# A change to a kernel

A Trainium2 kernel in raw Bass. Each change is traced through the code before it is run; then its result is given, and at the end why.

## The inputs

From the reference program:

~~~python
kernel_name = 'mk_xattn_ffn_d2_seqx_r4_e7d21c'
~~~

The reference program's inputs, by name, type and shape:

~~~text
x: float32 [4, 1024, 256]
ctx_1024: float32 [4, 154, 256]
mask_Bx1x1xS2_ik0: int32 [4, 1, 1, 154]
L0_xattn_W: float32 [256, 512]
L0_xattn_b: float32 [256]
L0_ffn_Wg: float32 [8, 256]
L0_ffn_W1: float32 [8, 512, 256]
L0_ffn_W2: float32 [8, 256, 512]
L0_ffn_W3: float32 [8, 512, 256]
L1_xattn_W_out: float32 [256, 256]
L1_ffn_w_gate: float32 [768, 256]
L1_ffn_w_up: float32 [768, 256]
L1_ffn_w_down: float32 [256, 768]
~~~

## The kernel

This version passes the check below. Parts that the changes do not touch are left out, as marked.

~~~python
from contextlib import ExitStack
import numpy as np
import concourse.bass as bass
from concourse import mybir
F32 = mybir.dt.float32
F32R = mybir.dt.float32r
BF16 = mybir.dt.bfloat16
F16 = mybir.dt.float16
I32 = mybir.dt.int32
U32 = mybir.dt.uint32
I16 = mybir.dt.int16
U16 = mybir.dt.uint16
# ... lines 13 to 15 left out
P = 128
B, L, D = 4, 1024, 256
N = B * L
NT = N // P
BT = L // P
DC = D // P
S2 = 154
SR = S2 - P
E, CAP, H = 8, 512, 512
# ... lines 25 to 29 left out
HI = 768
HIC = HI // P
DIGITS = 15
QB = 32
EPS = 1e-5
STEP = 4
NS = NT // STEP
PAIRS = HIC // 2
FT = NS * PAIRS
TB = STEP * P
FW = 2 * TB
UP = (NS - 1, NS - 2) + tuple(range(NS - 2))
KEPT = NS - 2
SPILL = 6
# ... lines 44 to 54 left out
    expert, pair = p % E, 4 * (p // E % 4) + p // 32
# ... lines 56 to 93 left out
        self.eng, self.sem, self.n = eng, sem, 0
    def step(self, ins):
        ins.then_inc(self.sem, 1)
        self.n += 1
    def wait(self):
        self.eng.wait_ge(self.sem, self.n)
    def link(self, ins):
        self.step(ins)
        self.wait()
# ... lines 103 to 135 left out
def row_variance(dve, ch, stats, var, tmp):
    ch.step(dve.tensor_tensor(tmp, stats[:, :, 1], stats[:, :, 4], ALU.subtract))
    ch.link(dve.tensor_tensor(var, stats[:, :, 2], stats[:, :, 5], ALU.add))
    ch.step(dve.scalar_tensor_tensor(tmp, tmp, 0.25, tmp, ALU.mult, ALU.mult))
    ch.link(dve.tensor_scalar(var, var, 1.0 / D, EPS, ALU.mult, ALU.add))
    ch.link(dve.tensor_tensor(var, var, tmp, ALU.add))
def row_rstd(dve, ch, root, var, rstd, tmp):
    ch.link(dve.reciprocal(rstd, root))
    ch.link(dve.scalar_tensor_tensor(tmp, rstd, -0.5, rstd, ALU.mult, ALU.mult))
    ch.link(dve.tensor_tensor(tmp, tmp, var, ALU.mult))
    ch.link(dve.scalar_tensor_tensor(rstd, tmp, 1.5, rstd, ALU.add, ALU.mult))
# ... lines 147 to 163 left out
    for _ in range(3):
# ... lines 165 to 167 left out
def build(nc, a, out):
    with ExitStack() as ctx:
        def sem(name):
            return ctx.enter_context(nc.semaphore(name))
        def sb(stack, name, shape, dt=F32):
            return stack.enter_context(nc.sbuf_tensor(name, shape, dt))
        bank = [ctx.enter_context(nc.psum_tensor(f"bank{i}", [P, 1024], F32)) for i in range(4)]
        x3_dram = nc.dram_tensor("x3_dram", (N, D), F32, kind="Internal").ap()
        x2_dram = nc.dram_tensor("x2_dram", (N, D), F32, kind="Internal").ap()
        xs_dram = nc.dram_tensor("xs_dram", (KEPT, P, 2 * DC * STEP * P), F32R, kind="Internal").ap()
        p_dram = nc.dram_tensor("p_dram", (SPILL, P, 2 * STEP * P), F32, kind="Internal").ap()
        row_dram = nc.dram_tensor("row_dram", (N, ROW), F32, kind="Internal").ap()
        def tiles(dram):
            return dram.rearrange("(t p) d -> p t d", p=P)
# ... lines 182 to 184 left out
        stats = sb(ctx, "stats", [P, NT, 6])
        mean = sb(ctx, "mean", [P, NT])
        rstd = sb(ctx, "rstd", [P, NT])
        var = sb(ctx, "var", [P, NT])
        root = sb(ctx, "root", [P, NT])
        tmp = sb(ctx, "tmp", [P, NT])
# ... lines 191 to 194 left out
        peak = sb(ctx, "peak", [P, NS + 5 * FT + 2])
        amax, am1 = sb(ctx, "amax", [P, 2]), sb(ctx, "am1", [1, 2])
        qs = sb(ctx, "qs", [P, 16])
        xr = sb(ctx, "xr", [P, NT, D])
        resid = ctx.enter_context(ExitStack())
        PR, G, GH, MW, SW = HEADS // 2, 4, 4, 32, 64
        NKB, NKH = GH, 6
        K0, Kr0 = sb(resid, "K0", [P, PR, 2, P], F32R), sb(resid, "Kr0", [P, G, 2, P], F32R)
# ... lines 203 to 243 left out
        sg = sb(l0, "sg", [P, 2 * P])
        shift = sb(l0, "shift", [P, NT])
# ... lines 246 to 253 stand in the diff
            b_bc, bias = sb(st, "b_bc", [P, D]), sb(st, "bias", [P, B, D])
            ctxT, csum = sb(st, "ctxT", [P, B, DC, S2]), sb(st, "csum", [P, B, DC])
            summed = wh0[:].rearrange("p m w -> p (m w)")[:, 0:B * DC * S2].rearrange("p (b c s) -> p b c s", b=B, c=DC)
            xT = [sb(st, f"xT{i}", [P, STEP, DC, P]) for i in range(RING)]
# ... lines 258 to 262 left out
            product = [bank[2][:, 0:512], bank[2][:, 512:1024], bank[3][:, 0:512]]
            early, dots = bank[3][:, 512:1024], bank[3][:, 512:768]
            gate_sums = bank[3][:, 0:E]
# ... lines 266 to 272 stand in the diff
                sem("s_" + n) for n in "x var root mm x1 st t2 x1T sc".split())
# ... lines 274 to 277 left out
            with nc.Block() as block:
                @block.sync
                def _(sp):
                    def rows(n):
                        t = slice(*x_parts[n])
                        sp.dma_start(xr[:, t, :], tiles(a["x"])[:, t, :]).then_inc(x_in[n], 16)
# ... lines 284 to 290 stand in the diff
                        sp.dma_start(tiles(x2_dram)[:, t, :], x1[:, t, :]).then_inc(x1_out, 16)
# ... lines 292 to 317 left out
                def _(act):
                    act.dma_start(wx1T[:], a["wx1T"].rearrange("(c p) e -> p c e", p=P)).then_inc(w1_in, 16)
                    act.dma_start(wgT[:], a["wgT"].rearrange("(c p) e -> p c e", p=P)).then_inc(w1_in, 16)
# ... lines 321 to 327 stand in the diff
                        t = slice(b * BT, (b + 1) * BT) if b < B else slice(0, NT)
# ... lines 329 to 521 left out
                @block.tensor
# ... lines 523 to 529 stand in the diff
                            for c in range(DC):
                                mm = pe.matmul(product[u % 3][:, k * D:(k + 1) * D], xT[s % RING][:, u % 2 * UT + k, c, :], wx1T[:, c, :],
# ... lines 532 to 597 left out
        e_xT, e_xh, e_xl, e_h, e_gate, e_hT, e_hh, e_hl, e_y, e_yw, e_put, e_wh, e_wl, e_half = (
            sem("e_" + n) for n in "xT xh xl h gate hT hh hl y yw put wh wl half".split())
# ... lines 600 to 825 left out
        with ExitStack() as st:
            se = st.enter_context(ExitStack())
            wi = x1[:].rearrange("p t d -> p (t d)")[:, NW:NW + NW // 2].bitcast(I16)
            QE = NW // QB // E
# ... lines 830 to 842 left out
            QT = 4
# ... lines 844 to 854 left out
            attT = place(14, 2).rearrange("p (c t) -> p c t", c=DC)
# ... lines 856 to 867 left out
# ... lines 868 to 876 stand in the diff
                eng.dma_start(V[b % 2][:], a["vx"][b]).then_inc(v_in[b % 2], 16)
                eng.dma_start(Vr[b % 2][:], a["vr"][b]).then_inc(v_in[b % 2], 16)
# ... lines 879 to 896 stand in the diff
            TB_USES = [("tb", 0, 0), ("mx", 0, 0), ("mx", 0, 1), ("mx", 0, 2), ("mx", 0, 3), ("qt", 0, 0)]
# ... lines 898 to 908 left out
            TURN = {use: (n % 2, n // 2) for n, use in enumerate(TB_USES)}
# ... lines 910 to 912 left out
            pair = bank[0:2]
# ... lines 914 to 918 left out
            def wait_done(eng, *use):
                i, n = TURN[use]
                eng.wait_ge(done[i], n + 1)
            def attention_sync(sp):
                sp.wait_ge(e_yw, YW)
                value_loads(sp, 0)
# ... lines 925 to 934 stand in the diff
# ... lines 935 to 940 left out
# ... lines 941 to 947 stand in the diff
                for t in (K[1], Kr[1]):
                    pool.memset(t[:].bitcast(F32), 0.0).then_inc(k_set, 1)
            def attention_gpsimd(pool):
                def split(s):
                    pool.wait_ge(q_q, s * QT + QT)
                    if s:
                        wait_full(pool, "qt", s - 1, QT - 1)
                    pool.tensor_copy(qx[:, :, :, 0:HD], q[:]).then_inc(q_qx, 1)
                    pool.tensor_copy(qx[:, :, :, 2 * HD:3 * HD], q[:]).then_inc(q_qx, 1)
                    pool.wait_ge(q_qx, s * 3 + 1)
                    pool.tensor_tensor(qx[:, :, :, HD:2 * HD], q[:], qx[:, :, :, 0:HD].bitcast(F32), ALU.subtract).then_inc(q_qx, 1)
# ... lines 959 to 963 left out
                for s in range(NQ):
                    if s + 2 < NQ:
                        split(s + 2)
            def attention_vector(dve):
# ... lines 968 to 977 stand in the diff
                    dve.wait_ge(f_st, QT)
                    row_variance(dve, ch, stats[:, t, :], var[:, t], tmp[:, t])
# ... lines 980 to 1031 left out
                def added(s):
                    i, n = TURN["wo", s, 0]
# ... lines 1034 to 1039 stand in the diff
                        dve.bn_stats(stats[:, t, :], xr[:, t, :]).then_inc(q_st, 1)
                def final_norms(first, last):
                    t = slice(first * QT, last * QT)
                    dve.wait_ge(q_st, last * QT)
# ... lines 1044 to 1050 stand in the diff
                def largest_normal(s):
# ... lines 1052 to 1055 left out
                def work(kind, s):
# ... lines 1057 to 1071 left out
                    if kind == "wo" and 0 <= s:
# ... lines 1073 to 1078 stand in the diff
                        keys((s + 1) // 2, "remainders")
# ... lines 1080 to 1086 left out
                count = {}
# ... lines 1088 to 1091 left out
            def attention_scalar(act):
# ... lines 1093 to 1120 left out
                def features(s):
                    if s >= 0:
                        i, n = TURN["at", s, 0]
# ... lines 1124 to 1130 stand in the diff
                    act.copy(xnT[:, b, :], pair[i][:]).then_inc(done[i], 1)
# ... lines 1132 to 1139 left out
                def filler(kind, s):
# ... lines 1141 to 1147 left out
                    if kind == "out":
# ... lines 1149 to 1154 stand in the diff
                    if kind == "key" and s % 2 == 1 and s + 1 < NQ:
# ... lines 1156 to 1161 left out
                count = {}
# ... lines 1163 to 1170 left out
            def attention_tensor(pe):
# ... lines 1172 to 1260 left out
                def features(s):
                    if s < 0:
                        return
                    dst, sent = claimed("at", s, 0)
# ... lines 1265 to 1269 left out
                def project(s, half):
                    if s < 0:
# ... lines 1272 to 1288 stand in the diff
                    for c in range(DC):
# ... lines 1290 to 1300 left out
                for g in range(2):
                    for c in range(3):
                        for n in range(DC):
                            at = 2 * HIC * D + n * HI + (g * 3 + c) * P
# ... lines 1305 to 1308 left out
                pe.wait_ge(f_one, 1)
# ... lines 1310 to 1315 stand in the diff
                    i = count[kind, s] = count.get((kind, s), -1) + 1
# ... lines 1317 to 1328 left out
                def kept_running(n):
                    for _ in range(n):
                        pe.matmul(bank[2][:, 0:QN], identr[:], K0[:, 0:2].rearrange("p n o s -> p (n o s)"), start=True, stop=True)
# ... lines 1332 to 1357 left out
            top, top_gq, top_sq = sb(fs, "top", [P, 2]), sb(fs, "top_gq", [P, 1], I16), sb(fs, "top_sq", [P, 1], U16)
# ... lines 1359 to 1365 left out
                xnT = sb(first, "xnT", [P, NS, FW])
                high = sb(first, "high", [P, 16, FW])
            sb(fs, "weights_place", [P, 2 * DC * HI])
            back = sb(fs, "back", [P, 4, FW])
# ... lines 1370 to 1375 left out
            gslot = ([low[:, i, :] for i in range(6)] + [xrf[:, i * FW:(i + 1) * FW] for i in range(8)] +
                     [high[:, i, :] for i in range(10)])
            uslot = ([high[:, 10 + i, :] for i in range(6)] + [uxz[:]] + [xnT[:, i, :] for i in range(8)] +
                     gslot[0:SPILL] + [bank[j][:] for j in range(PAIRS)])
            SENT = FT - PAIRS
            pslot = [back[:, 2, :], back[:, 3, :], back[:, 0, :], back[:, 1, :], uslot[0], uslot[1]] + gslot[SPILL:]
# ... lines 1382 to 1384 left out
            gq = [gring[:, i * TB:(i + 1) * TB].bitcast(I16) for i in range(3)]
            sq = [uring[:, i * TB:(i + 1) * TB].bitcast(U16) for i in range(3)]
            uq = [uring[:, i * TB:(i + 1) * TB].bitcast(I16) for i in range(3)]
# ... lines 1388 to 1410 stand in the diff
                sp.wait_ge(u_mm, 2 * FT)
# ... lines 1412 to 1418 stand in the diff
                    sp.dma_start(x3[i % 2][:].rearrange("p (k d) -> p k d", k=STEP), tiles(x3_dram)[:, t, :]).then_inc(m_x[i % 2], 16)
                sp.wait_ge(k_p2, FT)
# ... lines 1421 to 1429 left out
                for half in range(2):
                    sp.wait_ge(m_y, NS + half)
                    t = slice(DOWN[i] * STEP + 2 * half, DOWN[i] * STEP + 2 * half + 2)
                    sp.dma_start(tiles(out)[:, t, :], y[i % 2][:, half * TB:(half + 1) * TB].rearrange("p (k d) -> p k d", k=2)).then_inc(m_out[i % 2], 16)
                sp.wait_ge(m_out[0], 16 * (NS // 2))
# ... lines 1435 to 1441 stand in the diff
                for s in range(2, NS):
                    pool.wait_ge(u_x, s + 1)
                    pool.tensor_copy(xnT[:, s, :], uxi[s % 2]).then_inc(u_y, 1)
                    pool.wait_ge(u_y, s - 1)
                    pool.wait_ge(u_h, s + 1)
                    pool.tensor_tensor(ux[s % 2][:, 1, :], xnT[:, s, :], ux[s % 2][:, 0, :].bitcast(F32), ALU.subtract).then_inc(u_lp, 1)
# ... lines 1448 to 1457 stand in the diff
                    dve.tensor_reduce(amax[:, 0:cols], peaks, AX.X, ALU.max).then_inc(y_dve, 1)
# ... lines 1459 to 1464 left out
                def remainders(wT, cols, n):
                    dve.wait_ge(u_wh, n)
                    dve.tensor_tensor(uwl[:].rearrange("p (c n) -> p c n", c=DC)[:, :, cols], wT[:, :, cols],
                                      uwh[:].rearrange("p (c n) -> p c n", c=DC)[:, :, cols].bitcast(F32), ALU.subtract).then_inc(u_wl, 1)
                def gate_weights(j):
# ... lines 1470 to 1475 stand in the diff
                def lower(s):
                    dve.wait_ge(u_h, s + 1)
# ... lines 1478 to 1480 left out
                dve.wait_ge(h_am, NS)
                got = spread(0, peak[:, 0:NS], gate_weights)
# ... lines 1483 to 1489 stand in the diff
                lower(1)
# ... lines 1491 to 1508 left out
                def largest_up(r):
                    if r < SENT:
                        dve.wait_ge(u_f, FT + r + 1)
# ... lines 1512 to 1522 stand in the diff
                                             accum_out=peak[:, PK_P + n:PK_P + n + 1]).then_inc(k_p, 1)
                def top_product():
                    dve.wait_ge(k_top, 3)
# ... lines 1526 to 1538 stand in the diff
                dve.wait_ge(u_um, FT)
# ... lines 1540 to 1547 left out
                dve.wait_ge(m_w, 1)
                dve.tensor_tensor(uwl[:], wdownT[:].rearrange("p c d -> p (c d)"), uwh[:].bitcast(F32), ALU.subtract).then_inc(m_w, 1)
# ... lines 1550 to 1557 stand in the diff
                largest_out(FT - 1)
                dve.wait_ge(k_om, FT)
# ... lines 1560 to 1565 left out
                def added_half(half):
                    i, cols = NS - 1, slice(half * TB, (half + 1) * TB)
# ... lines 1568 to 1572 left out
                def added(i):
# ... lines 1574 to 1577 left out
                    dve.scalar_tensor_tensor(y[i % 2], bank[i % 2][:], qs[:, 2:3], x3[i % 2][:], ALU.mult, ALU.add).then_inc(m_y, 1)
# ... lines 1579 to 1585 stand in the diff
                added_half(0)
                added_half(1)
            def ffn_scalar(act):
# ... lines 1589 to 1595 stand in the diff
                        act.wait_ge(u_l, s - 1)
                    else:
                        act.wait_ge(u_lp, s - 3)
                    act.activation(uxi[s % 2], xnT[:, s, :], ACT.Copy, scale=qs[:, 1:2]).then_inc(u_x, 1)
# ... lines 1600 to 1608 stand in the diff
                    for j in range(PAIRS):
                        n = s * PAIRS + j
# ... lines 1611 to 1614 left out
                        if s == NS - 1:
                            cols = slice(j * 2 * P, (j + 1) * 2 * P)
                            act.copy(uwh[:].rearrange("p (c n) -> p c n", c=DC)[:, :, cols], wupT[:, :, cols]).then_inc(u_wh, 1)
# ... lines 1618 to 1623 stand in the diff
                up_out(0)
                act.wait_ge(y_qs, 2)
                gate_integers(0)
# ... lines 1627 to 1633 stand in the diff
                    if n == 0:
                        act.wait_ge(k_top, 1)
# ... lines 1636 to 1642 left out
                for i in range(FT):
                    n = ORDER[i]
# ... lines 1645 to 1665 stand in the diff
                        out_integers(t + 1)
                    out_upper(t)
            def ffn_tensor(pe):
                def spread(i, cols):
                    pe.wait_ge(y_dve, 2 * i + 1)
                    for c in range(cols):
                        mm = pe.transpose(bank[3][0:1, c * P:(c + 1) * P], amax[:, c:c + 1], ident)
# ... lines 1673 to 1698 stand in the diff
                        pe.wait_ge(u_lp, s - 1)
                    product(ux[s % 2], j, LOWER).then_inc(u_mm, 1)
                for r in range(FT):
                    q, j = r // PAIRS, r % PAIRS
# ... lines 1703 to 1723 stand in the diff
                                               w[:, c * D:(c + 1) * D], start=(o is oh and w is uwh and c == 0 and k % 2 == 0),
# ... lines 1725 to 1732 stand in the diff
                        mm.then_inc(m_t, 1)
# ... lines 1734 to 1740 left out
            with nc.Block() as block:
                @block.sync
                def _(sp):
# ... lines 1744 to 1754 left out
                def _(pool):
# ... lines 1756 to 1767 left out
                    gathered(1)
# ... lines 1769 to 1780 stand in the diff
                @block.vector
                def _(dve):
# ... lines 1783 to 1967 left out
~~~

## The check

Each version is built for the chip and then run in the instruction-level simulator with its race detector on. The run must end, and the outputs must be finite and agree with the reference within bounds. A version can fail by a data race, a semaphore race, a deadlock, NaN or inf, wrong values, a read of memory that it has not written, or a refusal by the build. The simulator fills memory that was never written with NaN and refuses most reads of bytes that still belong to an earlier tile.

## Change 1, to the kernel above

~~~diff
--- before.py
+++ after.py
@@ -246,8 +246,9 @@
         grid = sb(l0, "grid", [P, G_END])
         blk16, tri16 = sb(l0, "blk16", [P, P], BF16), sb(l0, "tri16", [P, P], BF16)
         x1_out = sem("x1_out")
+        RING = 4
+        rows_in = [sem(f"rows_in{i}") for i in range(RING)]
         with ExitStack() as st:
-            RING = 4
             wgT = sb(st, "wgT", [P, DC, E])
             wx1T, wx2T = sb(st, "wx1T", [P, DC, D]), sb(st, "wx2T", [P, DC, D])
             wgz = sb(st, "wgz", [P, DC, 56])
@@ -266,7 +267,6 @@
             bias_rows = [bank[1][:, 0:D], bank[0][:, 0:D], bank[0][:, 512:512 + D], early[:, 0:D]]
             x_parts = [(0, STEP), (STEP, BT)] + [(b * BT, (b + 1) * BT) for b in range(1, B)]
             x_in = [sem(f"x_in{n}") for n in range(B + 1)]
-            xT_in = [sem(f"xT_in{i}") for i in range(RING)]
             cst_in, w1_in, ctx0_in, ctx_in, w2_in = (sem(n + "_in") for n in "cst w1 ctx0 ctx w2".split())
             s_dve, s_once, s_sums, s_copy, s_bias, s_csum, s_xb = (sem("s_" + n) for n in "dve once sums copy bias csum xb".split())
             s_x, s_var, s_root, s_mm, s_x1, s_st, s_t2, s_x1T, s_sc = (
@@ -284,7 +284,7 @@
                     def turned_rows(s):
                         if s >= RING:
                             sp.wait_ge(s_mm, 2 * (s - RING) + 2)
-                        sp.dma_start(xT[s % RING][:], a["xT"][s]).then_inc(xT_in[s % RING], 16)
+                        sp.dma_start(xT[s % RING][:], a["xT"][s]).then_inc(rows_in[s % RING], 16)
                     def stored(b):
                         t = slice(b * BT, (b + 1) * BT)
                         sp.wait_ge(s_x1, (b + 1) * BT)
@@ -321,7 +321,7 @@
                     act.dma_start(ctxT[:, 0], a["ctxT"][:, 0]).then_inc(ctx0_in, 16)
                     act.dma_start(wx2T[:], a["wx2T"].rearrange("(c p) e -> p c e", p=P)).then_inc(w2_in, 16)
                     act.dma_start(b_bc[:], a["b"].rearrange("(o d) -> o d", o=1).broadcast_to([P, D])).then_inc(w2_in, 16)
-                    act.dma_start(xT[0][:], a["xT"][0]).then_inc(xT_in[0], 16)
+                    act.dma_start(xT[0][:], a["xT"][0]).then_inc(rows_in[0], 16)
                     act.dma_start(ctxT[:, 1:B], a["ctxT"][:, 1:B]).then_inc(ctx_in, 16)
                     act.preload_act_table(ACT.Sqrt)
                     def rooted(b):
@@ -523,7 +523,7 @@
                 def _(pe):
                     def times_w1(u):
                         s = u // 2
-                        pe.wait_ge(xT_in[s % RING], 16 * (s // RING + 1))
+                        pe.wait_ge(rows_in[s % RING], 16 * (s // RING + 1))
                         if u >= 3:
                             pe.wait_ge(s_x1, UT * (u - 2))
                         for k in range(UT):
@@ -868,9 +868,9 @@
             q = sb(st, "q", [P, QT, HEADS, HD])
             raw = sb(st, "kraw", [P, PR, S2]), sb(st, "kbraw", [P, G, S2])
             v_in = [sem(f"v_in{i}") for i in range(2)]
-            f_in = [sem(f"f_in{s}") for s in range(NQ)]
-            f_first = [sem(f"f_first{t}") for t in range(QT)]
-            q_root = sem("q_root")
+            f_in, x3_out = [sem(f"f_in{s}") for s in range(NQ // 2)], sem("x3_out")
+            EARLIER = 16 * (NS // RING)
+            q_var, q_root, at_half, wo_half, added_half = (sem(n) for n in "q_var q_root at_half wo_half added_half".split())
             FIRST_VAR = 5
             f_st, f_norm, f_cp, f_wt, f_rs, f_one = (sem("f_" + n) for n in "st norm cp wt rs one".split())
             def value_loads(eng, b):
@@ -879,18 +879,18 @@
             PE_WORK = {"m": ("mx", 1), "q": ("qt", 1), "b": ("tb", 2), "a": ("at", -1), "w": ("wo", -1), "W": ("wo2", -1),
                        "M": ("mx", 0), "Q": ("qt", 0), "B": ("tb", 1), "x": ("xt", 0)}
             ACT_WORK = {"q": ("qt", 1), "c": ("tb", 2), "f": ("at", -1), "o": ("out", 0), "k": ("key", 0), "Q": ("qt", 0), "C": ("tb", 1),
-                        "x": ("xt", 0), "W": ("split", 0)}
+                        "x": ("xt", 0), "W": ("split", 0), "S": ("table", 0), "R": ("root", 0)}
             DVE_WORK = {"m": ("mx", 1), "n": ("norm", 0), "y": ("query", 2), "A": ("wo", -1), "v": ("var", -1), "x": ("mask", 0), "r": ("rest", 0),
                         "M": ("mx", 0), "Y": ("query", 0), "Z": ("query", 1), "s": ("stat", 0), "R": ("root", 0),
-                        "H": ("final", 0), "N": ("normal", 0), "P": ("peak", 0)}
+                        "H": ("final", 0), "L": ("last", -1), "E": ("end", 0), "N": ("normal", 0), "P": ("peak", 0)}
             FIRST_PE = ("M", "MMM", "MQMMM", "MM", "M", "QM", "BQ", "", "mm", "mm", "", "", "", "mm", "mm", "mm", "m", "m", "mqm", "mqmqbq")
             LATER_PE = ("mm", "m", "m", "m", "mm", "mm", "m", "am", "", "wWm", "qm", "q", "", "qm", "", "m", "m", "", "b", "q")
             FIRST_ACT = ("", "", "Q", "", "", "", "Q", "ooCQ", "", "", "", "", "", "", "o", "", "", "o", "q", "qqcq")
             LATER_ACT = ("", "", "o", "", "", "", "", "o", "fk", "", "k", "q", "oq", "", "q", "", "", "o", "", "cq")
             FIRST_DVE, SECOND_DVE, LATER_DVE = "sRYssMMMMRMMMnMMMMMMMMZMxmmymmnmmmmmmmmmnmmnm", "ssssmmmmmmmnmmmsmRAmnmrmmymnnv", "mmmmmmmnmmmynmAmmxrmnmmnv"
-            END_PE = ("", "", "x", "x", "", "a", "x", "wW", "x", "x", "x", "x", "x")
-            END_ACT = ("", "", "o", "x", "x", "", "", "f", "xW", "x", "x", "x", "x", "x")
-            LAST_DVE, END_DVE = "HNPnNPNPnANPvnNPn", "NPnHNPAvHNP"
+            END_PE = ("", "", "x", "", "x", "a", "x", "wW", "x", "x", "x", "x", "x")
+            END_ACT = ("", "", "o", "x", "xS", "", "", "f", "xW", "x", "x", "Rx", "x", "x")
+            LAST_DVE, END_DVE = "HNPnNPNPnANPvnNPn", "NPnHNPLENP"
             def by_step(s, first, later, end):
                 table = first if s == 0 else end if s == NQ else later
                 return table + ("",) * (UNITS - len(table))
@@ -925,10 +925,10 @@
                 sp.dma_start(woT[:], a["woT"].rearrange("(c p) e -> p c e", p=P)).then_inc(w_in, 16)
                 sp.wait_ge(e_put, PUT)
                 for t in range(QT):
-                    sp.dma_start(xr[:, t, :], tiles(x2_dram)[:, t, :]).then_inc(f_first[t], 16)
+                    sp.dma_start(xr[:, t, :], tiles(x2_dram)[:, t, :]).then_inc(rows_in[t], 16)
                 for s in range(1, NQ):
                     t = slice(s * QT, (s + 1) * QT)
-                    sp.dma_start(xr[:, t, :], tiles(x2_dram)[:, t, :]).then_inc(f_in[s], 16)
+                    sp.dma_start(xr[:, t, :], tiles(x2_dram)[:, t, :]).then_inc(f_in[s // 2], 16)
                 for b in range(1, B):
                     sp.wait_ge(k_kb, b * NKB)
                     sp.wait_ge(k_lo, b * NKH)
@@ -941,7 +941,9 @@
                 for s in range(NQ):
                     t = slice(s * QT, (s + 1) * QT)
                     wait_done(sp, "wo", s, 0)
-                    sp.dma_start(tiles(x3_dram)[:, t, :], xr[:, t, :]).then_inc(f_in[s], 16)
+                    if s:
+                        sp.wait_ge(x3_out, 16 * s)
+                    sp.dma_start(tiles(x3_dram)[:, t, :], xr[:, t, :]).then_inc(x3_out, 16)
             def attention_clears(pool):
                 pool.memset(qx[:, :, :, MROW + 1:SW].bitcast(F32), 0.0).then_inc(k_set, 1)
                 pool.memset(qb[:, :, :, HD + 1:MW], 0.0).then_inc(k_set, 1)
@@ -968,10 +970,10 @@
                 ch = Chain(dve, f_norm)
                 def statistics(s):
                     if s:
-                        dve.wait_ge(f_in[s], 16)
+                        dve.wait_ge(f_in[s // 2], 32 if s >= 2 else 16)
                     for t in range(s * QT, (s + 1) * QT):
                         if s == 0:
-                            dve.wait_ge(f_first[t], 16)
+                            dve.wait_ge(rows_in[t], EARLIER + 16)
                         dve.bn_stats(stats[:, t, :], xr[:, t, :]).then_inc(f_st, 1)
                 def first_norms():
                     t = slice(0, QT)
@@ -1034,6 +1036,32 @@
                     x = xr[:, s * QT:(s + 1) * QT, :]
                     dve.wait_ge(full[i], n + 1)
                     dve.tensor_tensor(x, x, pair[i][:].rearrange("p (k d) -> p k d", k=QT), ALU.add).then_inc(done[i], 1)
+                def added_last(s):
+                    i, n = TURN["wo", s, 0]
+                    for half in range(2):
+                        t = s * QT + 2 * half
+                        x = xr[:, t:t + 2, :]
+                        if half:
+                            dve.wait_ge(full[i], n + 1)
+                        else:
+                            dve.wait_ge(wo_half, 1)
+                        dve.tensor_tensor(x, x, pair[i][:, half * 2 * D:(half + 1) * 2 * D].rearrange("p (k d) -> p k d", k=2),
+                                          ALU.add).then_inc(done[i] if half else added_half, 1)
+                        if half:
+                            dve.wait_ge(done[i], n + 1)
+                        else:
+                            dve.wait_ge(added_half, 1)
+                        for k in range(2):
+                            dve.bn_stats(stats[:, t + k, :], xr[:, t + k, :]).then_inc(q_st, 1)
+                def last_norms(s):
+                    t = slice(s * QT, (s + 1) * QT)
+                    dve.wait_ge(q_st, (s + 1) * QT)
+                    row_variance(dve, ch, stats[:, t, :], var[:, t], tmp[:, t])
+                    dve.engine_nop().then_inc(q_var, 1)
+                    ch.link(dve.tensor_tensor(mean[:, t], stats[:, t, 1], stats[:, t, 4], ALU.add))
+                    ch.step(dve.tensor_scalar(mean[:, t], mean[:, t], 0.5, None, ALU.mult))
+                    dve.wait_ge(q_root, 2)
+                    row_rstd(dve, ch, root[:, t], var[:, t], rstd[:, t], tmp[:, t])
                 def measured(s):
                     wait_done(dve, "wo", s, 0)
                     for t in range(s * QT, (s + 1) * QT):
@@ -1044,7 +1072,7 @@
                     norm_variance(dve, ch, stats[:, t, :], mean[:, t], var[:, t], tmp[:, t])
                     norm_rsqrt(dve, ch, rstd[:, t], var[:, t], tmp[:, t])
                 def normal(s):
-                    dve.wait_ge(f_in[s], 32 if s else 16)
+                    dve.wait_ge(x3_out, 16 * s + 16)
                     for t in range(s * QT, (s + 1) * QT):
                         dve.tensor_scalar(xr[:, t, :], xr[:, t, :], mean[:, t:t + 1], rstd[:, t:t + 1],
                                           ALU.subtract, ALU.mult).then_inc(h_xn, 1)
@@ -1073,6 +1101,10 @@
                         added(s)
                     if kind == "var" and 0 <= s:
                         measured(s)
+                    if kind == "last":
+                        added_last(s)
+                    if kind == "end":
+                        last_norms(NQ - 1)
                     if kind == "mask" and s % 2 == 0 and s + 2 < NQ:
                         keys(s // 2 + 1, "mask")
                     if kind == "rest" and s % 2 == 1 and s + 1 < NQ:
@@ -1124,7 +1156,13 @@
                         act.wait_ge(full[i], n + 1)
                         if s:
                             wait_full(act, "wo", s - 1, 0)
-                        act.copy(attT.rearrange("p c t -> p (c t)"), pair[i][:]).then_inc(done[i], 1)
+                        if s < NQ - 1:
+                            act.copy(attT.rearrange("p c t -> p (c t)"), pair[i][:]).then_inc(done[i], 1)
+                        else:
+                            for half in range(2):
+                                cols = slice(half * 2 * P, (half + 1) * 2 * P)
+                                act.copy(attT[:, :, cols], pair[i][:].rearrange("p (c t) -> p c t", c=DC)[:, :, cols]).then_inc(
+                                    done[i] if half else at_half, 1)
                 def normal_turned(b):
                     i, n = TURN["xt", b, 0]
                     act.wait_ge(full[i], n + 1)
@@ -1149,6 +1187,12 @@
                         outputs(G * s - 1 + i)
                     if kind == "xt":
                         normal_turned(i)
+                    if kind == "table":
+                        act.preload_act_table(ACT.Sqrt)
+                    if kind == "root":
+                        t = slice((NQ - 1) * QT, NQ * QT)
+                        act.wait_ge(q_var, 1)
+                        act.activation(root[:, t], var[:, t], ACT.Sqrt).then_inc(q_root, 1)
                     if kind == "split":
                         act.wait_ge(f_cp, 2 * DC)
                         act.copy(uwh[:], wgateT[:].rearrange("p c n -> p (c n)")).then_inc(u_wh, 1)
@@ -1272,17 +1316,23 @@
                         return
                     if half == 0:
                         dst, sent = claimed("wo", s, 0)
-                        wait_done(pe, "at", s, 0)
+                        if s < NQ - 1:
+                            wait_done(pe, "at", s, 0)
+                        else:
+                            pe.wait_ge(at_half, 1)
                         pe.wait_ge(w_in, 16)
                     else:
                         i, _ = TURN["wo", s, 0]
                         dst, sent = pair[i], full[i]
+                        wait_done(pe, "at", s, 0)
                     for k in (2 * half, 2 * half + 1):
                         for c in range(DC):
                             mm = pe.matmul(dst[:, k * D:(k + 1) * D], attT[:, c, k * P:(k + 1) * P], woT[:, c, :],
                                            start=(c == 0), stop=(c == DC - 1))
                     if half:
                         mm.then_inc(sent, 1)
+                    elif s == NQ - 1:
+                        mm.then_inc(wo_half, 1)
                 def normal_turn(b):
                     dst, sent = claimed("xt", b, 0)
                     pe.wait_ge(h_xn, (b + 1) * QT)
@@ -1310,6 +1360,9 @@
                 def filler(kind, s):
                     if kind == "xt":
                         count[kind] = count.get(kind, -1) + 1
+                        if count[kind] == NQ - 1:
+                            pe.wait_ge(p_done, NQ * UNITS)
+                            kept_running(16)
                         normal_turn(count[kind])
                     if not 0 <= s < NQ:
                         return
@@ -1388,23 +1441,30 @@
             oi = gq + uq
             UPAT = {UP[r // PAIRS] * PAIRS + r % PAIRS: r for r in range(FT)}
             ORDER = [s * PAIRS + j for s in DOWN for j in range(PAIRS)]
+            GATES_BY_DVE = (3, 7, 11, 15, 19, 23)
             PK_G, PK_U, PK_P = NS, NS + 2 * FT, NS + 3 * FT + 1
             PK_O = NS + 4 * FT + 2
             h_xn, h_am, y_dve, y_pe, y_qs = (sem(n) for n in "h_xn h_am y_dve y_pe y_qs".split())
             u_wh, u_wl, u_x, u_h, u_l, u_lp, u_mm, u_f, u_am, u_um = (sem("u_" + n) for n in "wh wl x h l lp mm f am um".split())
-            u_y = sem("u_y")
-            u_ring = [sem(f"u_ring{s}") for s in range(KEPT)]
-            k_gq, k_sg, k_sq, k_p, k_top, k_uq, k_p2, k_om = (sem("k_" + n) for n in "gq sg sq p top uq p2 om".split())
-            k_home = [sem(f"k_home{n}") for n in range(SPILL)]
+            u_y, u_xf, u_hf = (sem("u_" + n) for n in "y xf hf".split())
+            u_sent, u_back = ([sem(f"u_{n}{i}") for i in range(2)] for n in ("sent", "back"))
+            k_gq, k_gd, k_sg, k_sq, k_p, k_top, k_uq, k_du, k_p2, k_om = (sem("k_" + n) for n in "gq gd sg sq p top uq du p2 om".split())
+            k_away, k_home = ([sem(f"k_{n}{i}") for i in range(2)] for n in ("away", "home"))
             m_w, m_i, m_h, m_l, m_t, m_y = (sem("m_" + n) for n in "w i h l t y".split())
             m_x, m_out = ([sem(f"m_{n}{i}") for i in range(2)] for n in ("x", "out"))
             def ffn_sync(sp):
+                def away(n):
+                    sp.wait_ge(k_p, n + 1)
+                    if n >= 2:
+                        sp.wait_ge(k_away[n % 2], 16 * (n // 2))
+                    sp.dma_start(p_dram[n], gslot[n]).then_inc(k_away[n % 2], 16)
                 for n in range(SPILL):
-                    sp.wait_ge(k_p, n + 1)
-                    sp.dma_start(p_dram[n], gslot[n]).then_inc(k_home[n], 16)
+                    away(n)
                 def home(n):
-                    sp.wait_ge(k_home[n], 16)
-                    sp.dma_start(pslot[n], p_dram[n]).then_inc(k_home[n], 16)
+                    sp.wait_ge(k_away[n % 2], 16 * (n // 2) + 16)
+                    if n >= 2:
+                        sp.wait_ge(k_home[n % 2], 16 * (n // 2))
+                    sp.dma_start(pslot[n], p_dram[n]).then_inc(k_home[n % 2], 16)
                 sp.wait_ge(u_mm, 2 * FT - PAIRS)
                 home(0)
                 home(1)
@@ -1412,7 +1472,7 @@
                 home(2)
                 home(3)
                 for n in (4, 5):
-                    sp.wait_ge(k_uq, ORDER.index(UP[0] * PAIRS + n - 4) + 1)
+                    sp.wait_ge(k_uq, ORDER.index(UP[0] * PAIRS + n - 4))
                     home(n)
                 def load(i):
                     t = slice(DOWN[i] * STEP, (DOWN[i] + 1) * STEP)
@@ -1435,7 +1495,7 @@
                 sp.wait_ge(m_out[1], 16 * (NS // 2 + 1))
             def ffn_gpsimd(pool):
                 def stored(s):
-                    pool.dma_start(xs_dram[s], ux[s % 2][:].rearrange("p a w -> p (a w)")).then_inc(u_ring[s], 16)
+                    pool.dma_start(xs_dram[s], ux[s % 2][:].rearrange("p a w -> p (a w)")).then_inc(u_sent[s % 2], 16)
                 for s in range(2):
                     pool.wait_ge(u_l, s + 1)
                     stored(s)
@@ -1448,10 +1508,17 @@
                     if s < KEPT:
                         pool.wait_ge(u_lp, s - 1)
                         stored(s)
-                for q in range(2, NS):
+                def rows_back(q):
                     pool.wait_ge(u_mm, FT + PAIRS * (q - 2) + PAIRS)
-                    pool.wait_ge(u_ring[UP[q]], 16)
-                    pool.dma_start(ux[1 - q % 2][:].rearrange("p a w -> p (a w)"), xs_dram[UP[q]]).then_inc(u_ring[UP[q]], 16)
+                    pool.wait_ge(u_sent[UP[q] % 2], 16 * (UP[q] // 2) + 16)
+                    pool.dma_start(ux[1 - q % 2][:].rearrange("p a w -> p (a w)"), xs_dram[UP[q]]).then_inc(u_back[q % 2], 16)
+                for n in range(FT):
+                    pool.wait_ge(k_sg, n + 1)
+                    if n >= 2:
+                        pool.wait_ge(k_p, n - 1)
+                    pool.tensor_scalar(sq[n % 3], gslot[n], 65536.0, 1.0, ALU.mult, ALU.mult).then_inc(k_sq, 1)
+                    if n % 3 == 0 and n // 3 + 2 < NS:
+                        rows_back(n // 3 + 2)
             def ffn_vector(dve, ch):
                 def spread(i, peaks, between):
                     cols = peaks.shape[1] if len(peaks.shape) == 3 else 1
@@ -1470,6 +1537,11 @@
                     remainders(wgateT, slice(j * 2 * P, (j + 1) * 2 * P), 1)
                 def up_weights(j):
                     remainders(wupT, slice(j * 2 * P, (j + 1) * 2 * P), 2 + j)
+                def first_integers():
+                    wait_done(dve, "xt", 0, 0)
+                    for c in range(DC):
+                        cols = slice(c * TB, (c + 1) * TB)
+                        dve.tensor_scalar(uxi[0][:, cols], xnT[:, 0, cols], qs[:, 1:2], None, ALU.mult).then_inc((u_xf, u_x)[c], 1)
                 def integers(s):
                     wait_done(dve, "xt", s, 0)
                     dve.tensor_scalar(uxi[s % 2], xnT[:, s, :], qs[:, 1:2], None, ALU.mult).then_inc(u_x, 1)
@@ -1483,7 +1555,7 @@
                 ch.link(dve.tensor_scalar(qs[:, 0:1], got, 1.0 / QMAX, 1e-12, ALU.mult, ALU.max))
                 dve.reciprocal(qs[:, 1:2], qs[:, 0:1]).then_inc(y_qs, 1)
                 dve.wait_ge(y_qs, 1)
-                integers(0)
+                first_integers()
                 integers(1)
                 gate_weights(2)
                 lower(0)
@@ -1512,11 +1584,10 @@
                     else:
                         dve.wait_ge(u_mm, FT + r + 1)
                     largest(PK_U + r, uslot[r], u_um)
-                def rounded(n):
-                    dve.wait_ge(k_sg, n + 1)
-                    if n >= 3:
+                def gate_integers(n):
+                    if n in GATES_BY_DVE:
                         dve.wait_ge(k_p, n - 2)
-                    dve.tensor_scalar(sq[n % 3], gslot[n], 65536.0, 65535.0, ALU.mult, ALU.min).then_inc(k_sq, 1)
+                        dve.tensor_scalar(gq[n % 3], gslot[n], qs[:, 5:6], None, ALU.mult).then_inc(k_gd, 1)
                 def minus_product(n):
                     dve.wait_ge(k_sq, n + 1)
                     dve.tensor_tensor_reduce(gslot[n], gq[n % 3], sq[n % 3], -1.0, 0.0, ALU.mult, ALU.max,
@@ -1526,13 +1597,11 @@
                     ch.link(dve.tensor_scalar(top_sq[:], top[:, 1:2], 65536.0, 65535.0, ALU.mult, ALU.min))
                     ch.step(dve.tensor_tensor(peak[:, PK_P + FT:PK_P + FT + 1], top_gq[:], top_sq[:], ALU.mult))
                 largest_up(0)
-                rounded(0)
                 for n in range(FT):
                     if n + 1 < FT:
                         largest_up(n + 1)
                     minus_product(n)
-                    if n + 1 < FT:
-                        rounded(n + 1)
+                    gate_integers(n + 2)
                     if n == 2:
                         top_product()
                 dve.wait_ge(k_p, FT)
@@ -1550,8 +1619,13 @@
                 def largest_out(i):
                     dve.wait_ge(k_p2, i + 1)
                     largest(PK_O + i, pslot[ORDER[i]], k_om)
+                dve.tensor_scalar(uq[0], uslot[UPAT[ORDER[0]]], qs[:, 10:11], None, ALU.mult).then_inc(k_du, 1)
                 for i in range(FT):
-                    dve.wait_ge(k_uq, i + 1)
+                    if i == 0:
+                        dve.wait_ge(k_du, 1)
+                        dve.wait_ge(k_gq, FT - len(GATES_BY_DVE) + 1)
+                    else:
+                        dve.wait_ge(k_uq, i)
                     dve.tensor_tensor(pslot[ORDER[i]], gq[i % 3], uq[i % 3], ALU.mult).then_inc(k_p2, 1)
                     if i:
                         largest_out(i - 1)
@@ -1579,7 +1653,7 @@
                 for t in range(FT):
                     if t % PAIRS == 2 and t > PAIRS:
                         added(t // PAIRS - 1)
-                    dve.wait_ge(m_h, t + 1)
+                    dve.wait_ge(m_h, t + 2)
                     if t >= 3:
                         dve.wait_ge(m_t, t - 2)
                     dve.tensor_tensor(ol[t % 3][:], oi[t % 6], oh[t % 3][:].bitcast(F32), ALU.subtract).then_inc(m_l, 1)
@@ -1589,7 +1663,7 @@
                 def upper(s):
                     act.wait_ge(u_x, s + 1)
                     if s >= 2:
-                        act.wait_ge(u_ring[s - 2], 16)
+                        act.wait_ge(u_sent[s % 2], 16 * (s // 2))
                     act.copy(ux[s % 2][:, 0, :], uxi[s % 2]).then_inc(u_h, 1)
                 def integers(s):
                     if s < 4:
@@ -1600,9 +1674,12 @@
                 def up_out(r):
                     act.wait_ge(u_mm, FT + r + 1)
                     if r >= SENT - SPILL:
-                        act.wait_ge(k_home[r - SENT + SPILL], 16)
+                        act.wait_ge(k_away[(r - SENT) % 2], 16 * ((r - SENT + SPILL) // 2) + 16)
                     act.copy(uslot[r], bank[r % PAIRS][:]).then_inc(u_f, 1)
-                upper(0)
+                for c in range(DC):
+                    cols = slice(c * TB, (c + 1) * TB)
+                    act.wait_ge((u_xf, u_x)[c], 1)
+                    act.copy(ux[0][:, 0, cols], uxi[0][:, cols]).then_inc((u_hf, u_h)[c], 1)
                 upper(1)
                 act.preload_act_table(ACT.Sigmoid)
                 for s in range(NS):
@@ -1618,6 +1695,8 @@
                     if s + 2 < NS:
                         upper(s + 2)
                 def gate_integers(n):
+                    if n in GATES_BY_DVE:
+                        return
                     if n >= 3:
                         act.wait_ge(k_p, n - 2)
                     act.activation(gq[n % 3], gslot[n], ACT.Copy, scale=qs[:, 5:6]).then_inc(k_gq, 1)
@@ -1627,7 +1706,10 @@
                 for n in range(FT):
                     if n + 1 < FT:
                         gate_integers(n + 1)
-                    act.wait_ge(k_gq, n + 1)
+                    if n in GATES_BY_DVE:
+                        act.wait_ge(k_gd, GATES_BY_DVE.index(n) + 1)
+                    else:
+                        act.wait_ge(k_gq, sum(k not in GATES_BY_DVE for k in range(n + 1)))
                     act.activation(gslot[n], gq[n % 3], ACT.Sigmoid, scale=qs[:, 4:5]).then_inc(k_sg, 1)
                     if n + 1 < SENT:
                         up_out(n + 1)
@@ -1645,21 +1727,27 @@
                     if i >= 3:
                         act.wait_ge(k_p2, i - 2)
                     if n < SPILL:
-                        act.wait_ge(k_home[n], 32)
+                        act.wait_ge(k_home[n % 2], 16 * (n // 2) + 16)
                     act.activation(gq[i % 3], pslot[n], ACT.Copy, scale=qs[:, 11:12]).then_inc(k_gq, 1)
-                    act.activation(uq[i % 3], uslot[UPAT[n]], ACT.Copy, scale=qs[:, 10:11]).then_inc(k_uq, 1)
+                    if i:
+                        act.activation(uq[i % 3], uslot[UPAT[n]], ACT.Copy, scale=qs[:, 10:11]).then_inc(k_uq, 1)
                 def out_integers(t):
                     if t >= 6:
                         act.wait_ge(m_l, t - 5)
                     act.activation(oi[t % 6], pslot[ORDER[t]], ACT.Copy, scale=qs[:, 3:4]).then_inc(m_i, 1)
+                def first_half(m):
+                    cols = slice(m * TB, (m + 1) * TB)
+                    act.activation(oi[0][:, cols], pslot[ORDER[0]][:, cols], ACT.Copy, scale=qs[:, 3:4]).then_inc(m_i, 1)
+                    act.wait_ge(m_i, m + 1)
+                    act.copy(oh[0][:, cols], oi[0][:, cols]).then_inc(m_h, 1)
                 def out_upper(t):
-                    act.wait_ge(m_i, t + 1)
+                    act.wait_ge(m_i, t + 2)
                     if t >= 3:
                         act.wait_ge(m_t, t - 2)
                     act.copy(oh[t % 3][:], oi[t % 6]).then_inc(m_h, 1)
                 act.wait_ge(y_qs, 4)
-                out_integers(0)
-                out_upper(0)
+                first_half(0)
+                first_half(1)
                 out_integers(1)
                 for t in range(1, FT):
                     if t + 1 < FT:
@@ -1673,26 +1761,34 @@
                     mm.then_inc(y_pe, 1)
                     pe.wait_ge(y_dve, 2 * i + 2)
                     pe.matmul(bank[3][:, TB:TB + cols], ones[0:1, :], am1[:, 0:cols], start=True, stop=True).then_inc(y_pe, 1)
-                def product(x, j, parts):
+                def product(x, j, parts, halves=False):
                     for w, part in parts:
                         for m in range(2):
                             cols = j * 2 * P + m * P
                             for c in range(DC):
+                                if halves and c == 1 and m == 0 and part == 0 and w is uwh:
+                                    pe.wait_ge(u_h, 1)
                                 mm = pe.matmul(bank[j][:, m * TB:(m + 1) * TB], w[:, c * HI + cols:c * HI + cols + P],
                                                x[:, part, c * TB:(c + 1) * TB], start=(w is uwh and part == 0 and c == 0),
                                                stop=(part == 1 and c == DC - 1), skip_group_check=True)
                     return mm
+                def kept_warm(n):
+                    for _ in range(n):
+                        pe.matmul(bank[2][:, 0:TB], uwh[:, 0:P], uwh[:, 0:TB], start=True, stop=True)
                 UPPER, LOWER = ((uwh, 0), (uwl, 0)), ((uwh, 1),)
                 spread(0, 1)
+                kept_warm(6)
                 for n in range(FT):
                     s, j = n // PAIRS, n % PAIRS
                     if s == 0:
                         pe.wait_ge(u_wl, j + 1)
                     else:
                         pe.wait_ge(u_f, n - 2)
-                    if j == 0:
+                    if n == 0:
+                        pe.wait_ge(u_hf, 1)
+                    elif j == 0:
                         pe.wait_ge(u_h, s + 1)
-                    product(ux[s % 2], j, UPPER)
+                    product(ux[s % 2], j, UPPER, halves=(n == 0))
                     if j == 0 and s < 2:
                         pe.wait_ge(u_l, s + 1)
                     elif j == 0:
@@ -1703,21 +1799,24 @@
                     if q == 0:
                         pe.wait_ge(u_wl, PAIRS + j + 1)
                     if q >= 2 and j == 0:
-                        pe.wait_ge(u_ring[UP[q]], 32)
+                        pe.wait_ge(u_back[q % 2], 16 * (q // 2))
                     pe.wait_ge(u_f, FT + r - 2)
                     product(ux[1 - q % 2], j, UPPER + LOWER).then_inc(u_mm, 1)
                     if r == 0:
                         spread(1, 2)
                 spread(2, 2)
+                pe.wait_ge(m_w, 2)
+                pe.wait_ge(k_om, FT - 4)
+                kept_warm(28)
                 spread(3, 1)
-                pe.wait_ge(m_w, 2)
+                kept_warm(5)
                 for t in range(FT):
                     i, j = t // PAIRS, t % PAIRS
                     if j == 0 and i >= 2:
                         pe.wait_ge(m_y, i - 1)
-                    pe.wait_ge(m_h, t + 1)
-                    def part(o, ws, k):
-                        for m in range(2):
+                    pe.wait_ge(m_h, t + 2 if t else 1)
+                    def part(o, ws, k, ms=range(2)):
+                        for m in ms:
                             for w in ws:
                                 c = j * 2 + m
                                 mm = pe.matmul(bank[i % 2][:, k * D:(k + 1) * D], o[t % 3][:, m * TB + k * P:m * TB + (k + 1) * P],
@@ -1725,8 +1824,11 @@
                                                stop=(o is ol and c == HIC - 1), skip_group_check=True)
                         return mm
                     if t < FT - 1:
-                        for k in range(STEP):
-                            part(oh, (uwh, uwl), k)
+                        for ms in ((0,), (1,)) if t == 0 else (range(2),):
+                            if t == 0:
+                                pe.wait_ge(m_h, ms[0] + 1)
+                            for k in range(STEP):
+                                part(oh, (uwh, uwl), k, ms)
                         pe.wait_ge(m_l, t + 1)
                         for k in range(STEP):
                             mm = part(ol, (uwh,), k)
@@ -1769,12 +1871,12 @@
                     for e in range(E):
                         if e + 2 < E:
                             gathered(e + 2)
+                        if e == E - 1:
+                            pool.wait_ge(e_y, e + 2)
+                            attention_clears(pool)
                         if e:
                             pool.wait_ge(e_put, e * (16 * CT))
                             pool.sem_inc(e_free, 1)
-                        if e == E - 1:
-                            pool.wait_ge(e_y, e + 2)
-                            attention_clears(pool)
                         scattered(e)
                     attention_gpsimd(pool)
                     ffn_gpsimd(pool)
~~~

### Trace

1. The hunks in order.
   - `xT_in` becomes `rows_in` (4 semaphores) at outer scope.
   - `f_in` is paired, `f_first` is folded into `rows_in`, and `x3_out` is new.
   - New tables add work letters S, R, L and E.
   - `added_last` and `last_norms` are new. `normal` waits `x3_out`.
   - The last `features`/`project` are halved. `kept_running(16)` comes before the last turn.
   - FFN semaphores are paired: `u_sent`, `u_back`, `k_away`, `k_home`.
   - Gpsimd takes `sq`. Vector takes six gate integers and the first `uq`.
   - Integers are split in halves at both ends. `kept_warm` writes `bank[2]`.
   - `attention_clears` moves before the `e_put` wait.

2. Can `rows_in` be met by the wrong load? NS = 32/4 = 8 and RING = 4, so each semaphore gets two xT loads, 32 in all. Load s=4 waits `s_mm` for the use of s=0, which waited 16. The third increment is issued after `e_put`. `EARLIER` = 16*2 = 32, and `rows_in[t] >= 48` needs all three. Closed.

3. `f_in[s // 2]`: s=1 alone increments `f_in[0]`, and the wait is 16. s=2 and 3 share `f_in[1]`; both wait 32, the full total, so a partial fill cannot pass. s=6,7 are the same on `f_in[3]`. This respects the one-semaphore warning the Trainium skill gives on its DMA page, since the full sum of all loads is awaited.

4. `x3_out`: store s waits `16 * s` before issue, so stores are serial. `normal(s)` waits 16s+16: 16 at s=0, 64 at s=3, 128 at s=7. Each is met only by its own store. Closed.

5. The last block, s=7. PE half 0 writes columns 0:512 of `pair[i]`, which is one 2 KiB bank, then `wo_half`. Half 1 writes 512:1024, the other bank, while vector reads the first. No bank conflict. `done[i]` increments only at half 1, so sync and others still see a whole add. Each half's `bn_stats` waits its own add through `added_half` or `done[i]`. The `attT` halves are columns 0:256 and 256:512, matching k=0,1 and k=2,3, with waits on `at_half` and `done`. The later `def added_half(half)` sits inside the FFN function and does not hide the semaphore here.

6. `last_norms`: `row_variance` ends in a link, then the nop increments `q_var`. Scalar does Sqrt and increments `q_root`, awaited at 2. The first count is in left-out lines; `root` work existed already. `row_rstd` links each dependent step, and the unlinked `mean` write is counted by the next link. The letters also balance: N occurs 5 times in `LAST_DVE` and 3 in `END_DVE`, 8 in all; x in `END_PE` is still 8. PE reaches xt 7 only after wo; vector reaches its last N after L and E. No cycle is seen. Table switch S comes after earlier work, and copies need no special table.

7. `kept_running(16)` writes `bank[2]` after `p_done >= NQ * UNITS`, so the readers that count on `p_done` have finished. It reads `identr` and `K0`, both written before. Whether later tiles share their bytes is not printed.

8. First integers: c=0 gives `u_xf`, c=1 gives `u_x`=1, and `integers(1)` gives 2. Scalar copies c=0 (`u_hf`) then c=1 (`u_h`=1). PE order is w, m, c: m=0,c=0 runs after `u_hf`, and c=1 waits `u_h`. Lower(0) waits `u_h >= 1`, and the Trainium skill's TensorE page states that ScalarE is strict FIFO, so the first copy precedes. Closed.

9. Spilling x: `upper(s)` waits `u_sent[s % 2] >= 16*(s//2)`: s=2 gives 16, s=4 gives 32. That also orders stores 0, 2, 4. `rows_back(q)`: UP = 7,6,0,...,5. q=2 waits `u_sent[0]` 16 and q=7 waits `u_sent[1]` 48. `u_back`: q=2 and 3 need 16, q=4 needs 32; the next load waits `u_mm` after PE used the last. Serial.

10. Can Gpsimd hang between `sq` and `rows_back`? At n=3 `rows_back(3)` waits u_mm 24+6=30, so product r=5. That needs `u_f` 27, so up_out(2), called in scalar's loop n=1. Already behind. `sq[n % 3]` reuse waits `k_p` n-1, above the n-2 needed. The operand is SBUF, so legal there. The clamp at 65535 is gone: a sigmoid that rounds to 65536 would depend on the U16 conversion. That needs a gate near 12 or more; the inputs are normalised, and nothing printed shows such gates.

11. Gate integers: set {3,...,23}. Vector makes n+2 after product n, so 3 after product 1 and 23 after product 21. `gq[0]` for n=3 waits `k_p` 1. Scalar waits `k_gd` 1 for n=3, 6 for n=23; for others the running count of `k_gq` ends at 18. No wait looks forward.

12. `k_away`/`k_home`: n=0..5 in pairs of 16, 32, 48, each issued after its predecessor of the same parity. r=15 maps to n=0; (15-21)%2 = 0. Agreed.

13. First `uq` on vector: the i=0 product waits `k_du` 1 and `k_gq` 18+1=19; i>=1 waits `k_uq` i. `home(4)` waits `ORDER.index(...)`, consistent with one fewer increment unless that block is first, when the wait is zero. `DOWN` is not printed, so this stays open. The `qs[:, 10:11]` write is also left out.

14. Output: `m_i` and `m_h` are 1,2 at t=0 and t+2 after; all waits agree. With halves, m=0 starts at k=0 and k=2, one per bank, and m=1 accumulates with c=1. Correct zero regions.

15. `kept_warm(6)` reads `uwh` after `y_dve` 2. `gate_weights`, handed to the spread as `between`, waits `u_wh`; its place is hidden. `kept_warm(28)` overwrites `bank[2]`, holding uslot[23], after `k_om >= 20`, so 20 products are consumed; `DOWN` decides the rest.

16. `attention_clears` at e=7 now precedes the seventh `e_free`. It waits `e_y >= 9`. A hang would need that `e_y` count to wait on the seventh `e_free` increment, which now follows the clears; those lines are left out. The clears touch what was already cleared before scatter 7.

17. No printed line gives a certain fault. The riskiest access is the `bank[2]` write of `kept_warm(28)`, closed by `pe.wait_ge(k_om, FT - 4)` unless s=5 comes last in `DOWN`. The moved clear is next. The forecast is a pass, with the hidden `DOWN`, `e_free` and shared bytes as the remaining doubt.

Verdict before the run: it passes the check (chance of passing: 64 in 100).

### Result

The version read memory that it had not written, or went out of bounds.

~~~text
RuntimeError: Attempt to read data for sbuf tensor K0 (id: 22) accessed memory that's potentially conflicting with
  - uwh (line 173, 
~~~

## Trying a fix

The message refuses a read of `K0` because its bytes now potentially conflict with `uwh`. Line 173 is the `return` of the helper `sb`, so it locates neither allocation; the rest is cut. Scalar's "W" filler writes all of `uwh` in `END_ACT[8]`, after its third "x". Turns alternate between two slots, so by PE's eighth turn this copy has likely run. There the added `kept_running(16)` still reads `K0[:, 0:2]`, although attention's use of the keys is over. That call sets the fault off. A repair must keep sixteen matmuls but take operands alive at that point. `uwh` is such a tile once `u_wh` is 1, and `kept_warm` already multiplies it by itself. Changing only this call leaves the helper's other callers alone.

~~~diff
--- before.py
+++ after.py
@@ -1363,5 +1363,7 @@
                         if count[kind] == NQ - 1:
                             pe.wait_ge(p_done, NQ * UNITS)
-                            kept_running(16)
+                            pe.wait_ge(u_wh, 1)
+                            for _ in range(16):
+                                pe.matmul(bank[2][:, 0:TB], uwh[:, 0:P], uwh[:, 0:TB], start=True, stop=True)
                         normal_turn(count[kind])
                     if not 0 <= s < NQ:
~~~

The late read of `K0` is gone, and `u_wh >= 1` orders scalar's only earlier write of `uwh` before the new reads. Scalar makes that copy before the turned blocks whose slots the eighth turn needs, so the wait should not close a cycle. The bank and the existing `p_done` wait stay as they were. The remaining risk is a second fault in the feed-forward part, chiefly `kept_warm(28)` over `bank[2]` under the unprinted `DOWN`, or the moved clears. Chance of passing: 77 in 100.

The patched version passed the check.

The run confirms that taking `K0` out of this call ends the refusal and that the rest passes the check; the patched version was not run on a chip. It cures the fault and keeps all sixteen matmuls. They now also wait for scalar's first copy into `uwh`, a wait that no run tested apart from the new operands. That "attention's use of the keys is over" rests on left-out lines.

## Why change 1 failed

The deciding rule stands under "The check": most reads of bytes that belong to another tile are refused, whatever was written there before. Before the change, no printed line of the last "xt" turn read `K0`, so its bytes could pass to the FFN buffer unharmed.

On a chip the harm is likely nil (not run). The product in `bank[2]` is used by no printed line, and the first FFN `product` there has `start=(w is uwh and part == 0 and c == 0)`, which overwrites it, as the Trainium skill's PSUM page states for a first matmul. Other `kept_running` calls are not printed.

The trace in hindsight. Step 7 is where it went wrong. It quoted the wait on `p_done` and said that the matmul reads `identr` and `K0`, "both written before". Having been written was taken as enough; whether `K0` still owned its bytes at the last "xt" was noted as unprinted and not pursued. Step 17 kept "shared bytes" only as remaining doubt.

The overlap itself cannot be derived from the printed lines, since the place of `uwh` is not among them. They do show a reason to rank this read highest. `K0` is entered on the separate stack `resid`, not `ctx`, while an FFN buffer is already filled at `END_ACT` index 8, four units before the new read at `END_PE` index 12. No printed wait ties the added `K0` read to that copy.

Step 17 instead named `kept_warm(28)` on `bank[2]` the riskiest access; the patched version leaves it as it was and passes.

To carry over. When a change adds a read late in a phase, such as a dummy warm-up matmul, check that its operands still own their bytes at that moment, not only that they were once written. A wait that frees the PSUM target does not cover the operands.
